# A change to a kernel

A Trainium2 kernel in raw Bass for eight cores. Each change is traced through the code before it is run; then its result is given, and at the end why.

## The inputs

The reference program's inputs, by name, type and shape, before any split over the cores:

~~~text
dense_ctx: float32 [1024, 16]
ids: int32 [1024, 32]
tbl_0: float32 [12500, 64]
tbl_1: float32 [125000, 64]
tbl_2: float32 [1250, 64]
tbl_3: float32 [125000, 64]
tbl_4: float32 [125000, 64]
tbl_5: float32 [1000, 64]
tbl_6: float32 [1250, 64]
tbl_7: float32 [1000, 64]
tbl_8: float32 [1250, 64]
tbl_9: float32 [1250, 64]
tbl_10: float32 [12500, 64]
tbl_11: float32 [1000, 64]
tbl_12: float32 [1000, 64]
tbl_13: float32 [1000, 64]
tbl_14: float32 [12500, 64]
tbl_15: float32 [1250, 64]
tbl_16: float32 [12500, 64]
tbl_17: float32 [1250, 64]
tbl_18: float32 [1250, 64]
tbl_19: float32 [1250, 64]
tbl_20: float32 [1250, 64]
tbl_21: float32 [12500, 64]
tbl_22: float32 [12500, 64]
tbl_23: float32 [1000, 64]
tbl_24: float32 [1000, 64]
tbl_25: float32 [12500, 64]
tbl_26: float32 [1000, 64]
tbl_27: float32 [1000, 64]
tbl_28: float32 [1000, 64]
tbl_29: float32 [1250, 64]
tbl_30: float32 [1250, 64]
tbl_31: float32 [1000, 64]
W_top1: float32 [208, 512]
b_top1: float32 [512]
W_top2: float32 [512, 256]
b_top2: float32 [256]
W_top3: float32 [256, 1]
L0_rec_w0: float32 [128, 1024]
L0_rec_b0: float32 [128]
L0_rec_w1: float32 [128, 2048]
L0_rec_b1: float32 [128]
~~~

## The kernel

This version passes the check below. Parts that the changes do not touch are left out, as marked.

~~~python
from contextlib import ExitStack
import numpy as np
import concourse.bass as bass
from concourse import mybir
F32 = mybir.dt.float32
F32R = mybir.dt.float32r
I32 = mybir.dt.int32
ALU = mybir.AluOpType
ACT = mybir.ActivationFunctionType
AXIS = mybir.AxisListType
CORES = 8
P = 128
FIELDS = 32
DIM = 64
HID = 64
DIRECT = 64
OUT = HID + DIRECT
N = 512
SPT = N // DIM
HALF = FIELDS // 2
GATHERS = FIELDS * SPT // P
X_ROWS = 2 * FIELDS
GROUPS = P // FIELDS
RIGHTS = FIELDS // GROUPS
UNIT = RIGHTS // 2
LEFTS = HID // FIELDS
PLAIN = (0, 0)
SPLIT = ((0, UNIT), (1, 0), (1, UNIT))
NSPLIT = len(SPLIT)
LEFT0_STEP = 4
X_SLOTS = 3
OTHER_SLOTS = 2
STACK_SLOTS = 2
PAIR_TILES = 2
ALONE = 2 * PAIR_TILES
SETS = ((2, 3, 4), (5, 6, 7))
SET_AT = (2, 8)
PAIR_ROWS = HALF * PAIR_TILES
STACK = 3 * PAIR_ROWS
EARLY_GATHERS = 10
EARLY_WRITES = 8
KIND_ALONE = UNIT
KIND_STACK = UNIT + 1
FIRST_KINDS = UNIT + 1
KINDS = FIRST_KINDS + PAIR_TILES
def build(nc, ids, table, w0_pairs, w0_stacks, w1_blocks, W_top1, W_top2, columns, dense, out):
    S = dense.shape[1]
    DENSE = dense.shape[0]
    TILES = S // SPT
    H1, H2 = W_top1.shape[1], W_top2.shape[1]
    M1, M2 = H1 // P, H2 // P
    LOW = DIRECT + DENSE
    assert FIELDS * 2 == HID == DIM and HALF * SPT == P and TILES % PAIR_TILES == 0
    assert M1 == 2 * LEFTS and M2 == 2 and LOW <= P and TILES > EARLY_GATHERS > EARLY_WRITES
    x_dram = nc.dram_tensor("x_rows", (TILES, X_ROWS, N), F32, kind="Internal").ap()
    with ExitStack() as ctx:
        def sb(name, shape, dt=F32):
            return ctx.enter_context(nc.sbuf_tensor(name, shape, dt))
        def ps(name, shape):
            return ctx.enter_context(nc.psum_tensor(name, shape, F32))
        def sem(name):
            return ctx.enter_context(nc.semaphore(name))
# ... lines 63 to 65 left out
        xrot = sb("xrot", [P, X_SLOTS, RIGHTS, N])
        xoth = sb("xoth", [P, OTHER_SLOTS, N])
        xlow = sb("xlow", [P, N])
        xhigh = sb("xhigh", [P, N])
        z0 = sb("z0", [P, UNIT, N])
        za = sb("za", [P, N])
        zq = sb("zq", [P, N])
        zqh = sb("zqh", [P, N], F32R)
        zql = sb("zql", [P, N], F32R)
# ... lines 75 to 79 left out
        sum_low = sb("sum_low", [P, S])
        sum_high = sb("sum_high", [P, S])
        w0 = sb("w0", [P, KINDS, OUT])
        wp = sb("wp", [P, PAIR_TILES, OUT], F32R)
        w1p = sb("w1p", [P, UNIT, OUT])
        w1h = sb("w1h", [P, NSPLIT, UNIT, OUT], F32R)
        w1l = sb("w1l", [P, NSPLIT, UNIT, OUT], F32R)
        cols = sb("cols", [P, columns.shape[1]])
# ... lines 88 to 92 left out
        w1s = flat[:, 2, 0:NSPLIT * UNIT * OUT].rearrange("p (i j o) -> p i j o", i=NSPLIT, j=UNIT)
        w0_st = hA[:, :, :].rearrange("p m s -> p (m s)").rearrange("p (e k o) -> p e k o", e=2, k=PAIR_TILES)
        flat_rows = rows[:, :, :, :].rearrange("p t g d -> p (t g d)")
        wA = flat_rows[:, 0:2 * H1].rearrange("p (k n) -> p k n", k=2)
# ... lines 97 to 102 left out
        y0 = ps("y0", [P, N])
        other = ps("other", [P, N])
        y1 = ps("y1", [P, 2, N])
        left = ps("left", [P, 2, LEFTS, N])
        topA = left[:, :, :, :].rearrange("p s l n -> p (s l) n")
        ids_in = sem("ids_in")
        rows_known = sem("rows_known")
        gathered = [sem(f"gathered{t}") for t in range(TILES)]
        x_written = [sem(f"x_written{t}") for t in range(TILES)]
        w0_in = sem("w0_in")
        cols_in = sem("cols_in")
        w1_in = [sem(f"w1_in{i}") for i in range(2)]
        w1p_in = sem("w1p_in")
        top_in = sem("top_in")
        w0_stack_in = sem("w0_stack_in")
        w0_folded = sem("w0_folded")
        stack_folded = sem("stack_folded")
        wp_high = sem("wp_high")
        wp_low = sem("wp_low")
        w1_high = sem("w1_high")
        w1_low = sem("w1_low")
# ... lines 124 to 127 left out
        other_ready = sem("other_ready")
        alone_in = [sem(f"alone_in{t}") for t in range(ALONE)]
        alone_made = sem("alone_made")
        set_in = sem("set_in")
        set_made = sem("set_made")
        set_high = sem("set_high")
        set_low = sem("set_low")
        stack_in = [sem(f"stack_in{s}") for s in range(STACK_SLOTS)]
        left_ready = [sem(f"left_ready{i}") for i in range(LEFTS)]
        z0_made = sem("z0_made")
        plain_made = sem("plain_made")
        z_made = [sem(f"z_made{i}") for i in range(NSPLIT)]
# ... lines 140 to 146 left out
        direct_summed = sem("direct_summed")
# ... lines 148 to 156 left out
        X_LOADS = GROUPS * 16
        OTHER_LOADS = GROUPS * 16
        STACK_LOADS = 3 * 16
        LEFT_PARTS = (2, 4)
        LOWER, UPPER = range(GROUPS // 2), range(GROUPS // 2, GROUPS)
        LAST = TILES - 1
        block = ctx.enter_context(nc.Block())
        def at_least(eng, s, value):
            if value > 0:
                eng.wait_ge(s, value)
        def view(ap, offset, dims):
            return bass.AP(ap.tensor, ap.offset + offset, [list(ap.ap[0])] + [list(d) for d in dims])
        def x_rows(t, row, dims):
            return bass.AP(x_dram.tensor, x_dram.offset + (t * X_ROWS + row) * N, [list(d) for d in dims])
        def set_pairs_before(k):
            return sum(len(s) for s in SETS[:k])
        def first_loads(t):
            return (t // X_SLOTS + (1 if t % X_SLOTS else 0)) * X_LOADS
        def second_loads(t):
            return (t // X_SLOTS + 1) * X_LOADS
        def load_x(eng, t, halves, groups=range(GROUPS)):
            s = t % X_SLOTS
            for h in halves:
                for g in groups:
                    src = x_rows(t, RIGHTS * g + UNIT * h, [[N, FIELDS], [1, UNIT * N]])
                    eng.dma_start(
                        xrot[FIELDS * g:FIELDS * (g + 1), s, UNIT * h:UNIT * (h + 1), :].rearrange("p j n -> p (j n)"),
                        src).then_inc((x_second_in if h else x_first_in)[s], 16)
        def load_start(eng, h, groups):
            n = UNIT // 2
            for g in groups:
                src = x_rows(0, RIGHTS * g + n * h, [[N, FIELDS], [1, n * N]])
                eng.dma_start(xrot[FIELDS * g:FIELDS * (g + 1), 0, n * h:n * (h + 1), :].rearrange("p j n -> p (j n)"),
                              src).then_inc(x_start_in[h], 16)
        def load_alone(eng, t):
            g = FIELDS * t
            for part, row in ((xlow, 0), (xhigh, HALF)):
                eng.dma_start(part[g:g + FIELDS, :],
                              x_rows(t, row, [[N, FIELDS], [1, N]])).then_inc(alone_in[t], 16)
        def write_x(eng, t, copy):
            dst = x_rows(t, copy * FIELDS, [[DIM, P], [HALF * N, GATHERS], [1, DIM]])
            eng.dma_start(dst, rows[:, t, :, :]).then_inc(x_written[t], 16)
        def load_other(eng, t, groups=range(GROUPS)):
            for g in groups:
                eng.dma_start(xoth[FIELDS * g:FIELDS * (g + 1), t % OTHER_SLOTS, :],
                              x_rows(t, LEFT0_STEP * g, [[N, FIELDS], [1, N]])).then_inc(other_in[t % OTHER_SLOTS], 16)
        @block.gpsimd
        def _(pool):
            pool.wait_ge(ids_in, 16)
            nc.gpsimd.tensor_tensor(
                table_rows[:].rearrange("p (t g) -> p t g", g=GATHERS),
                id_base[:, 0:GATHERS * TILES].rearrange("p (t g) -> p t g", g=GATHERS),
                view(id_base[:], GATHERS * TILES, [[0, TILES], [1, GATHERS]]),
                ALU.add).then_inc(rows_known, 1)
            pool.wait_ge(rows_known, 1)
            def gather(t, g):
                n = GATHERS * t + g
                pool.indirect_dma_start(
                    out=rows[:, t, g, :], out_offset=None, in_=table,
                    in_offset=bass.IndirectOffsetOnAxis(ap=table_rows[:, n:n + 1], axis=0),
                ).then_inc(gathered[t], 16)
            def low1(i, t):
                pool.wait_ge(z_high[i], t + 1)
                at_least(pool, low_done[i], t)
                nc.gpsimd.tensor_tensor(zl[:, i, :, :], z[:, i, :, :], zh[:, i, :, :].bitcast(F32),
                                        ALU.subtract).then_inc(z_low[i], 1)
            for t in range(EARLY_GATHERS):
                for g in range(GATHERS):
                    gather(t, g)
            for t in range(TILES):
                low1(0, t)
                if t + EARLY_GATHERS < TILES:
                    gather(t + EARLY_GATHERS, 0)
                if t < LAST:
                    low1(1, t)
                if t + EARLY_GATHERS < TILES:
                    gather(t + EARLY_GATHERS, 1)
                if t < LAST - 1:
                    low1(2, t)
        @block.sync
        def _(sp):
            sp.dma_start(id_base[:], ids).then_inc(ids_in, 16)
            def load_set(k):
                for m, n in enumerate(SETS[k]):
                    g = PAIR_ROWS * m
                    both = [[N, HALF], [X_ROWS * N, PAIR_TILES], [1, N]]
                    sp.dma_start(xlow[g:g + PAIR_ROWS, :], x_rows(PAIR_TILES * n, 0, both)).then_inc(set_in, 16)
                    sp.dma_start(xhigh[g:g + PAIR_ROWS, :], x_rows(PAIR_TILES * n, HALF, both)).then_inc(set_in, 16)
            def stack_pair(n):
                k = next(k for k, s in enumerate(SETS) if n in s)
                g = PAIR_ROWS * SETS[k].index(n)
                s = n % STACK_SLOTS
                sp.wait_ge(set_high, k + 1)
                sp.wait_ge(set_low, k + 1)
                if n > SETS[0][0] + 1:
                    sp.wait_ge(l0_done, PAIR_TILES * (n - 1))
                for part, source in enumerate((zqh, zqh, zql)):
                    sp.dma_start(zps[PAIR_ROWS * part:PAIR_ROWS * (part + 1), s, :].bitcast(F32),
                                 source[g:g + PAIR_ROWS, :].bitcast(F32)).then_inc(stack_in[s], 16)
            sp.wait_ge(gathered[0], 16 * GATHERS)
            write_x(sp, 0, 0)
            sp.wait_ge(gathered[1], 16 * GATHERS)
            write_x(sp, 1, 0)
            sp.wait_ge(x_written[0], 32)
            load_other(sp, 0, LOWER)
            load_start(sp, 0, LOWER)
            load_start(sp, 1, LOWER)
            load_alone(sp, 0)
            load_x(sp, 0, [1], LOWER)
            sp.wait_ge(x_written[1], 32)
            load_other(sp, 1, LOWER)
            load_x(sp, 1, [0], LOWER)
            load_alone(sp, 1)
            for t in range(2, 4):
                sp.wait_ge(gathered[t], 16 * GATHERS)
                for copy in range(2):
                    write_x(sp, t, copy)
            load_x(sp, 1, [1])
            sp.wait_ge(x_written[2], 32)
            sp.wait_ge(other_ready, 1)
            load_other(sp, 2)
            load_alone(sp, 2)
            load_x(sp, 2, [0])
            sp.wait_ge(x_written[3], 32)
            load_alone(sp, 3)
            load_x(sp, 2, [1])
            for t in range(4, EARLY_WRITES):
                sp.wait_ge(gathered[t], 16 * GATHERS)
                for copy in range(2):
                    write_x(sp, t, copy)
            for t in range(TILES):
                if t + EARLY_WRITES < TILES:
                    sp.wait_ge(gathered[t + EARLY_WRITES], 16 * GATHERS)
                    for copy in range(2):
                        write_x(sp, t + EARLY_WRITES, copy)
                if t + 1 in SET_AT:
                    k = SET_AT.index(t + 1)
                    for m in SETS[k]:
                        for u in range(PAIR_TILES * m, PAIR_TILES * (m + 1)):
                            sp.wait_ge(x_written[u], 32)
                    if k:
                        sp.wait_ge(set_made, k)
                    else:
                        sp.wait_ge(alone_made, ALONE)
                    load_set(k)
                n = t // PAIR_TILES + 1
                if t % PAIR_TILES == 0 and ALONE <= PAIR_TILES * n < TILES:
                    stack_pair(n)
                if t + X_SLOTS < TILES:
                    u = t + X_SLOTS
                    sp.wait_ge(x_written[u], 32)
                    sp.wait_ge(other_ready, u - OTHER_SLOTS + 1)
                    load_other(sp, u)
                    sp.wait_ge(z_made[NSPLIT - 1], t + 1)
                    load_x(sp, u, range(2))
                if t == TILES - X_SLOTS:
                    for u in range(TILES):
                        sp.wait_ge(x_written[u], 32)
                    sp.dma_start(sum_low[DIRECT:LOW, :], dense).then_inc(top_in, 16)
                    sp.dma_start(wA[0:LOW, 0, :], W_top1[0:LOW, :]).then_inc(top_in, 16)
                    sp.dma_start(wA[:, 1, :], W_top1[LOW:LOW + OUT, :]).then_inc(top_in, 16)
                    sp.dma_start(wB, W_top2.rearrange("(m p) n -> p m n", p=P)).then_inc(top_in, 16)
            sp.wait_ge(y_ready, 1)
            sp.dma_start(out.rearrange("b a -> a b"), yrow[0:1, :]).then_inc(y_out, 16)
            sp.wait_ge(y_out, 16)
        @block.scalar
        def _(act):
            def place_other(t):
                act.wait_ge(other_in[t % OTHER_SLOTS], (t // OTHER_SLOTS + 1) * OTHER_LOADS)
                at_least(act, z0_made, 2 * t)
                nc.scalar.activation(other[:], xoth[:, t % OTHER_SLOTS, :], ACT.Copy).then_inc(other_ready, 1)
            def hidden_out(t, i):
                act.wait_ge(l0_done, t + 1)
                at_least(act, z_made[0 if i == 0 else NSPLIT - 1], t - 1)
                pieces = ((0, 0, HID), (HID, 0, HID)) if i == 0 else tuple(
                    (FIELDS * g, FIELDS * (1 - g % 2), FIELDS) for g in range(GROUPS))
                for dst, h, n in pieces:
                    nc.scalar.activation(left[dst:dst + n, t % 2, i, :], y0[DIRECT + h:DIRECT + h + n, :], ACT.Relu,
                                         bias=bias0[DIRECT + h:DIRECT + h + n, :]).then_inc(left_ready[i], 1)
            def direct_out(t):
                act.wait_ge(l0_done, t + 1)
                nc.scalar.activation(y0[0:DIRECT, :], y0[0:DIRECT, :], ACT.Relu,
                                     bias=bias0[0:DIRECT, :]).then_inc(direct_relu, 1)
            def last_out(t):
                act.wait_ge(low_done[NSPLIT - 1], t + 1)
                nc.scalar.activation(y1[:, t % 2, :], y1[:, t % 2, :], ACT.Relu, bias=bias1).then_inc(last_relu, 1)
            def round1(i, t):
                act.wait_ge(z_made[i], t + 1)
                at_least(act, high_done[i], t)
                at_least(act, z_low[i], t)
                nc.scalar.activation(zh[:, i, :, :], z[:, i, :, :], ACT.Copy).then_inc(z_high[i], 1)
            def round_set(k):
                act.wait_ge(set_made, k + 1)
                if k:
                    for s in range(STACK_SLOTS):
                        used = [n for n in range(SETS[0][0], SETS[k][0]) if n % STACK_SLOTS == s]
                        act.wait_ge(stack_in[s], len(used) * STACK_LOADS)
                rows_of = slice(0, PAIR_ROWS * len(SETS[k]))
                nc.scalar.activation(zqh[rows_of, :], zq[rows_of, :], ACT.Copy).then_inc(set_high, 1)
            def round_weights(units):
                act.wait_ge(w1_in[0 if units.start == 0 else 1], 16)
                nc.scalar.activation(w1h[:, units, :, :], w1s[:, units, :, :], ACT.Copy).then_inc(w1_high, 1)
            act.wait_ge(ids_in, 16)
            nc.scalar.activation(hB[:, 0, 0:1], id_base[:, 0:1].bitcast(F32), ACT.Copy)
            act.dma_start(w0_ab, w0_pairs).then_inc(w0_in, 16)
            act.wait_ge(gathered[0], 16 * GATHERS)
            write_x(act, 0, 1)
            act.wait_ge(gathered[1], 16 * GATHERS)
            write_x(act, 1, 1)
            act.wait_ge(x_written[0], 32)
            load_other(act, 0, UPPER)
            load_start(act, 0, UPPER)
            load_start(act, 1, UPPER)
            load_x(act, 0, [1], UPPER)
            act.dma_start(w1p[:], w1_blocks[:, 0, :, :]).then_inc(w1p_in, 16)
            act.dma_start(w1s[:, 0, :, :], w1_blocks[:, 1, :, :]).then_inc(w1_in[0], 16)
            act.dma_start(cols[:], columns).then_inc(cols_in, 16)
            place_other(0)
            act.wait_ge(x_written[1], 32)
            load_other(act, 1, UPPER)
            load_x(act, 1, [0], UPPER)
            act.dma_start(w1s[:, 1:, :, :], w1_blocks[:, 2:, :, :]).then_inc(w1_in[1], 16)
            act.dma_start(w0_st, w0_stacks).then_inc(w0_stack_in, 16)
            round_weights(slice(0, 1))
            act.wait_ge(cols_in, 16)
            hidden_out(0, 0)
            hidden_out(0, 1)
            direct_out(0)
            round_weights(slice(1, NSPLIT))
            for t in range(TILES):
                round1(0, t)
                if t == 0:
                    place_other(1)
                    act.wait_ge(stack_folded, 1)
                    nc.scalar.activation(wp[0:STACK, :, :], w0[0:STACK, KIND_STACK:KINDS, :],
                                         ACT.Copy).then_inc(wp_high, 1)
                if t:
                    last_out(t - 1)
                if t in SET_AT:
                    round_set(SET_AT.index(t))
                round1(1, t)
                if t + 1 < TILES:
                    hidden_out(t + 1, 0)
                round1(2, t)
                if t + 1 < TILES:
                    hidden_out(t + 1, 1)
                    direct_out(t + 1)
                if t + 2 < TILES:
                    place_other(t + 2)
            last_out(LAST)
            for m in range(0, M1, 2):
                act.wait_ge(hA_mm, m + 1)
# ... lines 409 to 414 left out
            act.wait_ge(y_mm, 1)
            nc.scalar.activation(yrow[0:1, :], y1[0:1, 0, 0:S], ACT.Copy).then_inc(y_ready, 1)
        @block.vector
        def _(dve):
            def low_weights(units):
                dve.wait_ge(w1_high, 1 if units.start == 0 else 2)
                nc.vector.tensor_tensor(w1l[:, units, :, :], w1s[:, units, :, :], w1h[:, units, :, :].bitcast(F32),
                                        ALU.subtract).then_inc(w1_low, 1)
            def low_stack():
                dve.wait_ge(wp_high, 1)
                mine = slice(PAIR_ROWS, 2 * PAIR_ROWS)
                nc.vector.tensor_tensor(wp[mine, :, :], w0[mine, KIND_STACK:KINDS, :], wp[mine, :, :].bitcast(F32),
                                        ALU.subtract).then_inc(wp_low, 1)
            def products0(t, halves=range(2)):
                s = t % X_SLOTS
                if t:
                    dve.wait_ge(x_first_in[s], first_loads(t))
                else:
                    dve.wait_ge(x_start_in[halves[0]], X_LOADS)
                dve.wait_ge(other_ready, t + 1)
                at_least(dve, l0_done, t)
                n = UNIT // 2 * len(halves)
                mine = slice(halves[0] * UNIT // 2, halves[0] * UNIT // 2 + n)
                nc.vector.tensor_tensor(z0[:, mine, :], view(other[:], 0, [[0, n], [1, N]]),
                                        xrot[:, s, mine, :], ALU.mult).then_inc(z0_made, len(halves))
            def products_alone(tiles):
                for t in tiles:
                    dve.wait_ge(alone_in[t], 32)
                mine = slice(FIELDS * tiles[0], FIELDS * (tiles[-1] + 1))
                nc.vector.tensor_tensor(za[mine, :], xlow[mine, :], xhigh[mine, :], ALU.mult).then_inc(alone_made, len(tiles))
            def products_set(k):
                dve.wait_ge(set_in, 32 * set_pairs_before(k + 1))
                if k:
                    dve.wait_ge(set_high, k)
                    dve.wait_ge(set_low, k)
                mine = slice(0, PAIR_ROWS * len(SETS[k]))
                nc.vector.tensor_tensor(zq[mine, :], xlow[mine, :], xhigh[mine, :], ALU.mult).then_inc(set_made, 1)
            def low_set(k):
                dve.wait_ge(set_high, k + 1)
                if k:
                    for s in range(STACK_SLOTS):
                        used = [n for n in range(SETS[0][0], SETS[k][0]) if n % STACK_SLOTS == s]
                        dve.wait_ge(stack_in[s], len(used) * STACK_LOADS)
                mine = slice(0, PAIR_ROWS * len(SETS[k]))
                nc.vector.tensor_tensor(zql[mine, :], zq[mine, :], zqh[mine, :].bitcast(F32),
                                        ALU.subtract).then_inc(set_low, 1)
            def operands(unit, t):
                i, first = unit
                s = t % X_SLOTS
                dve.wait_ge(left_ready[i], (t + 1) * LEFT_PARTS[i])
                if first:
                    dve.wait_ge(x_second_in[s], second_loads(t))
                elif t:
                    dve.wait_ge(x_first_in[s], first_loads(t))
                else:
                    for h in range(2):
                        dve.wait_ge(x_start_in[h], X_LOADS)
                return view(left[:, t % 2, i, :], 0, [[0, UNIT], [1, N]]), xrot[:, s, first:first + UNIT, :]
            def products_plain(t, halves):
                n = UNIT // halves
                hidden, x = operands(PLAIN, t)
                at_least(dve, plain_done, t)
                for h in range(halves):
                    mine = slice(n * h, n * (h + 1))
                    nc.vector.tensor_tensor(zp[:, mine, :], hidden[:, mine, :], x[:, mine, :],
                                            ALU.mult).then_inc(plain_made, 2 // halves)
            def products1(i, t):
                hidden, x = operands(SPLIT[i], t)
                at_least(dve, z_low[i], t)
                nc.vector.tensor_tensor(z[:, i, :, :], hidden, x, ALU.mult).then_inc(z_made[i], 1)
            def low1(i, t):
                dve.wait_ge(z_high[i], t + 1)
                at_least(dve, low_done[i], t)
                nc.vector.tensor_tensor(zl[:, i, :, :], z[:, i, :, :], zh[:, i, :, :].bitcast(F32),
                                        ALU.subtract).then_inc(z_low[i], 1)
            def sum_direct(t):
                dve.wait_ge(direct_relu, t + 1)
                nc.vector.reduce_sum(sum_low[0:DIRECT, t * SPT:(t + 1) * SPT],
                                     y0[0:DIRECT, :].rearrange("p (a d) -> p a d", d=DIM),
                                     axis=AXIS.X).then_inc(direct_summed, 1)
            def sum_last(t):
                dve.wait_ge(last_relu, t + 1)
                nc.vector.reduce_sum(sum_high[:, t * SPT:(t + 1) * SPT],
                                     y1[:, t % 2, :].rearrange("p (a d) -> p a d", d=DIM),
                                     axis=AXIS.X).then_inc(last_summed, 1)
            dve.wait_ge(w0_in, 16)
            nc.vector.tensor_tensor(w0[:, 0:FIRST_KINDS, :], w0_ab[:, 0, :, :], w0_ab[:, 1, :, :], ALU.add).then_inc(w0_folded, 1)
            dve.wait_ge(w0_folded, 1)
            nc.vector.tensor_copy(w0[0:FIELDS, 0, :], w0_ab[0:FIELDS, 0, 0, :]).then_inc(w0_folded, 1)
            for half in range(2):
                products0(0, [half])
            products_alone([0])
            low_weights(slice(0, 1))
            for t in range(TILES):
                products_plain(t, 1 if t else 2)
                products1(0, t)
                if t == 0:
                    low_weights(slice(1, NSPLIT))
                    dve.wait_ge(w0_stack_in, 16)
                    nc.vector.tensor_tensor(w0[:, KIND_STACK:KINDS, :], w0_st[:, 0, :, :], w0_st[:, 1, :, :],
                                            ALU.add).then_inc(stack_folded, 1)
                    products_alone([1])
                sum_direct(t)
                if t == 1:
                    products_alone([2, 3])
                if t + 1 < TILES:
                    products0(t + 1)
                if t == 0:
                    low_stack()
                if t == LAST:
                    low1(2, t - 1)
                products1(1, t)
                if t in SET_AT:
                    products_set(SET_AT.index(t))
                if t and t < LAST:
                    sum_last(t - 1)
                if t == 0:
                    dve.wait_ge(w1_low, 2)
                products1(2, t)
                if t in SET_AT:
                    low_set(SET_AT.index(t))
            sum_last(LAST - 1)
            low1(1, LAST)
            low1(2, LAST)
            sum_last(LAST)
            for m in range(1, M1, 2):
                dve.wait_ge(hA_mm, m + 1)
                nc.vector.tensor_scalar(hA[:, m, :], topA[:, m, 0:S], biasA[:, m:m + 1], 0.0, op0=ALU.add,
                                        op1=ALU.max).then_inc(hA_ready[1], 1)
        @block.tensor
        def _(pe):
            def layer0(t):
                if t:
                    for i in range(LEFTS):
                        pe.wait_ge(left_ready[i], t * LEFT_PARTS[i])
                    pe.wait_ge(direct_summed, t)
                for j in range(UNIT):
                    pe.wait_ge(z0_made, 2 * t + j * 2 // UNIT + 1)
                    nc.tensor.matmul(y0[:], w0[:, j, :], z0[:, j, :], start=(j == 0), stop=False)
                if t < ALONE:
                    pe.wait_ge(alone_made, t + 1)
                    mine = slice(FIELDS * t, FIELDS * t + HALF)
                    mm = nc.tensor.matmul(y0[:], w0[mine, KIND_ALONE, :], za[mine, :], start=False, stop=True)
                else:
                    n = t // PAIR_TILES
                    s = n % STACK_SLOTS
                    pe.wait_ge(stack_in[s], len([m for m in range(SETS[0][0], n + 1) if m % STACK_SLOTS == s]) * STACK_LOADS)
                    mm = nc.tensor.matmul(y0[:], wp[0:STACK, t % PAIR_TILES, :], zps[0:STACK, s, :], start=False, stop=True)
                mm.then_inc(l0_done, 1)
            def layer1_plain(t):
                at_least(pe, last_summed, t - 1)
                for j in range(UNIT):
                    pe.wait_ge(plain_made, 2 * t + j * 2 // UNIT + 1)
                    mm = nc.tensor.matmul(y1[:, t % 2, :], w1p[:, j, :], zp[:, j, :], start=(j == 0), stop=False)
                mm.then_inc(plain_done, 1)
            def layer1_high(i, t):
                pe.wait_ge(z_high[i], t + 1)
                for j in range(UNIT):
                    for w in (w1h, w1l):
                        mm = nc.tensor.matmul(y1[:, t % 2, :], w[:, i, j, :], zh[:, i, j, :], start=False, stop=False)
                mm.then_inc(high_done[i], 1)
            def layer1_low(i, t):
                pe.wait_ge(z_low[i], t + 1)
                for j in range(UNIT):
                    mm = nc.tensor.matmul(y1[:, t % 2, :], w1h[:, i, j, :], zl[:, i, j, :], start=False,
                                          stop=(i == NSPLIT - 1 and j == UNIT - 1))
                mm.then_inc(low_done[i], 1)
            pe.wait_ge(w0_folded, 2)
            layer0(0)
            pe.wait_ge(w1p_in, 16)
            for t in range(TILES):
                layer1_plain(t)
                if t:
                    layer1_low(2, t - 1)
                if t == 0:
                    pe.wait_ge(w1_low, 1)
                layer1_high(0, t)
                if t == ALONE - 1:
                    pe.wait_ge(wp_low, 1)
                if t + 1 < TILES:
                    layer0(t + 1)
                if t == LAST:
                    pe.wait_ge(top_in, 4 * 16)
                    pe.wait_ge(direct_summed, TILES)
                    pe.wait_ge(z_made[NSPLIT - 1], TILES)
                    for m in range(M1):
                        nc.tensor.matmul(topA[:, m, 0:S], wA[0:LOW, 0, m * P:(m + 1) * P], sum_low[0:LOW, :],
                                         start=True, stop=False)
                layer1_low(0, t)
                if t == 0:
                    pe.wait_ge(w1_low, 2)
                layer1_high(1, t)
                layer1_high(2, t)
                layer1_low(1, t)
            layer1_low(2, LAST)
            pe.wait_ge(last_summed, TILES)
            for m in range(M1):
                nc.tensor.matmul(topA[:, m, 0:S], wA[:, 1, m * P:(m + 1) * P], sum_high[:], start=False,
                                 stop=True).then_inc(hA_mm, 1)
            for a in range(M1):
                pe.wait_ge(hA_ready[a % 2], a // 2 + 1)
                for m in range(M2):
                    mm = nc.tensor.matmul((y0 if m else other)[:, 0:S], wB[:, a, m * P:(m + 1) * P], hA[:, a, :],
                                          start=(a == 0), stop=(a == M1 - 1))
                    if a == M1 - 1:
                        mm.then_inc(hB_mm, 1)
            for m in range(M2):
                pe.wait_ge(hB_ready, m + 1)
# ... lines 623 to 625 left out
def pair_fields():
    g, q = (a.reshape(P, 1) for a in np.unravel_index(np.arange(P), (GROUPS, FIELDS)))
    j = np.arange(UNIT).reshape(1, UNIT)
    left = np.broadcast_to((LEFT0_STEP * g + q) % FIELDS, (P, UNIT))
    right = (RIGHTS * g + j + q) % FIELDS
    r, tile = (a.reshape(P, 1) for a in np.unravel_index(np.arange(P) % PAIR_ROWS, (HALF, PAIR_TILES)))
    mine = (tile == np.arange(PAIR_TILES).reshape(1, PAIR_TILES)) & (np.arange(P).reshape(P, 1) < STACK)
    alone = q < HALF
    left = np.concatenate([left, np.where(alone, q, FIELDS), np.where(mine, r, FIELDS)], axis=1)
    right = np.concatenate([right, np.where(alone, q + HALF, FIELDS), np.where(mine, r + HALF, FIELDS)], axis=1)
    return left, right
def kernel(**inputs):
# ... lines 638 to 641 left out
    B = ids.shape[0]
    S = B // CORES
    TILES = S // SPT
# ... lines 645 to 648 left out
    def direct_first(w):
        return np.concatenate([w[HID:], w[:HID]], axis=0)
    w0 = direct_first(a["L0_rec_w0"]).reshape(OUT, FIELDS, FIELDS)
    w0 = np.pad(w0, ((0, 0), (0, 1), (0, 1))).transpose(1, 2, 0)
    left, right = pair_fields()
    both = np.stack([w0[left, right], w0[right, left]], axis=1)
    w0_pairs = np.ascontiguousarray(both[:, :, :FIRST_KINDS])
    w0_stacks = np.ascontiguousarray(both[:, :, FIRST_KINDS:])
# ... lines 657 to 660 left out
    w1_blocks = np.ascontiguousarray(np.stack(units, axis=1))
# ... lines 662 to 664 left out
    columns = np.concatenate([direct_first(a["L0_rec_b0"]).reshape(P, 1), a["L0_rec_b1"].reshape(P, 1),
                              a["b_top1"].reshape(-1, P).T, a["b_top2"].reshape(-1, P).T,
                              a["W_top3"].reshape(-1, P).T], axis=1)
    columns = np.ascontiguousarray(columns)
    maps = []
    for core in range(CORES):
        mine = slice(core * S, (core + 1) * S)
# ... lines 672 to 677 left out
    aps = {name: nc.dram_tensor(name, v.shape, mybir.dt.from_np(v.dtype), kind="ExternalInput").ap()
           for name, v in maps[0].items()}
    out = nc.dram_tensor("out_y", (S, 1), F32, kind="ExternalOutput").ap()
# ... lines 681 to 685 left out
~~~

## The check

Each version is built for the chip and then run in the instruction-level simulator with its race detector on. The run must end, and the outputs must be finite and agree with the reference within bounds. A version can fail by a data race, a semaphore race, a deadlock, NaN or inf, wrong values, a read of memory that it has not written, or a refusal by the build. The simulator fills memory that was never written with NaN and refuses most reads of bytes that still belong to an earlier tile. The race detector takes semaphore waits and drains, with what follows from them, as order. Queue order serves between TensorE's matmuls and transposes, except in the row-tile case below; on another engine it does not order a compute instruction's write after an earlier compute instruction's read, whatever the distance. It also counts as data races, when nothing orders them, two engines on one PSUM bank and 32-partition quadrant, reads included; two matmuls from different row tiles of one tiling mode into one bank and quadrant; and two Pool instructions in which different Q7 cores both read or both write the same 16 partitions, the cores being counted from each operand's start partition. A wait on an engine's compute instruction covers its earlier compute instructions. Most reads of SBUF or PSUM bytes last written under another tensor's name are refused, padding included.

## Change 1, to the kernel above

~~~diff
--- before.py
+++ after.py
@@ -33,12 +33,14 @@
 STACK_SLOTS = 2
 PAIR_TILES = 2
 ALONE = 2 * PAIR_TILES
+ALONE_EARLY = 2
 SETS = ((2, 3, 4), (5, 6, 7))
 SET_AT = (2, 8)
 PAIR_ROWS = HALF * PAIR_TILES
 STACK = 3 * PAIR_ROWS
-EARLY_GATHERS = 10
+EARLY_GATHERS = 12
 EARLY_WRITES = 8
+WARM_BEFORE, WARM_BETWEEN = 8, 3
 KIND_ALONE = UNIT
 KIND_STACK = UNIT + 1
 FIRST_KINDS = UNIT + 1
@@ -68,7 +70,7 @@
         xlow = sb("xlow", [P, N])
         xhigh = sb("xhigh", [P, N])
         z0 = sb("z0", [P, UNIT, N])
-        za = sb("za", [P, N])
+        za = sb("za", [P, 2, N])
         zq = sb("zq", [P, N])
         zqh = sb("zqh", [P, N], F32R)
         zql = sb("zql", [P, N], F32R)
@@ -103,8 +105,8 @@
         y0 = ps("y0", [P, N])
         other = ps("other", [P, N])
         y1 = ps("y1", [P, 2, N])
-        left = ps("left", [P, 2, LEFTS, N])
-        topA = left[:, :, :, :].rearrange("p s l n -> p (s l) n")
+        topA = ps("topA", [P, 2 * LEFTS, N])
+        left = topA[:, 0:LEFTS, :]
         ids_in = sem("ids_in")
         rows_known = sem("rows_known")
         gathered = [sem(f"gathered{t}") for t in range(TILES)]
@@ -117,6 +119,7 @@
         w0_stack_in = sem("w0_stack_in")
         w0_folded = sem("w0_folded")
         stack_folded = sem("stack_folded")
+        zeros_made = sem("zeros_made")
         wp_high = sem("wp_high")
         wp_low = sem("wp_low")
         w1_high = sem("w1_high")
@@ -128,6 +131,7 @@
         other_ready = sem("other_ready")
         alone_in = [sem(f"alone_in{t}") for t in range(ALONE)]
         alone_made = sem("alone_made")
+        alone_late_made = sem("alone_late_made")
         set_in = sem("set_in")
         set_made = sem("set_made")
         set_high = sem("set_high")
@@ -220,18 +224,45 @@
                 at_least(pool, low_done[i], t)
                 nc.gpsimd.tensor_tensor(zl[:, i, :, :], z[:, i, :, :], zh[:, i, :, :].bitcast(F32),
                                         ALU.subtract).then_inc(z_low[i], 1)
+            def products_alone_late():
+                for t in range(ALONE):
+                    pool.wait_ge(alone_in[t], 32)
+                nc.gpsimd.tensor_tensor(za[:, 1, :], xlow[:], xhigh[:], ALU.mult).then_inc(alone_late_made, 1)
+            def products_set(k):
+                pool.wait_ge(set_in, 32 * set_pairs_before(k + 1))
+                if k:
+                    pool.wait_ge(set_high, k)
+                    pool.wait_ge(set_low, k)
+                mine = slice(0, PAIR_ROWS * len(SETS[k]))
+                nc.gpsimd.tensor_tensor(zq[mine, :], xlow[mine, :], xhigh[mine, :], ALU.mult).then_inc(set_made, 1)
+            def low_set(k):
+                pool.wait_ge(set_high, k + 1)
+                if k:
+                    for s in range(STACK_SLOTS):
+                        used = [n for n in range(SETS[0][0], SETS[k][0]) if n % STACK_SLOTS == s]
+                        pool.wait_ge(stack_in[s], len(used) * STACK_LOADS)
+                mine = slice(0, PAIR_ROWS * len(SETS[k]))
+                nc.gpsimd.tensor_tensor(zql[mine, :], zq[mine, :], zqh[mine, :].bitcast(F32),
+                                        ALU.subtract).then_inc(set_low, 1)
             for t in range(EARLY_GATHERS):
                 for g in range(GATHERS):
                     gather(t, g)
+            pool.wait_ge(alone_made, ALONE_EARLY)
             for t in range(TILES):
+                if t in SET_AT:
+                    products_set(SET_AT.index(t))
                 low1(0, t)
                 if t + EARLY_GATHERS < TILES:
                     gather(t + EARLY_GATHERS, 0)
+                if t in SET_AT:
+                    low_set(SET_AT.index(t))
                 if t < LAST:
                     low1(1, t)
                 if t + EARLY_GATHERS < TILES:
                     gather(t + EARLY_GATHERS, 1)
-                if t < LAST - 1:
+                if t == 0:
+                    products_alone_late()
+                if t < LAST:
                     low1(2, t)
         @block.sync
         def _(sp):
@@ -256,7 +287,8 @@
             sp.wait_ge(gathered[0], 16 * GATHERS)
             write_x(sp, 0, 0)
             sp.wait_ge(gathered[1], 16 * GATHERS)
-            write_x(sp, 1, 0)
+            for copy in range(2):
+                write_x(sp, 1, copy)
             sp.wait_ge(x_written[0], 32)
             load_other(sp, 0, LOWER)
             load_start(sp, 0, LOWER)
@@ -264,9 +296,9 @@
             load_alone(sp, 0)
             load_x(sp, 0, [1], LOWER)
             sp.wait_ge(x_written[1], 32)
-            load_other(sp, 1, LOWER)
-            load_x(sp, 1, [0], LOWER)
             load_alone(sp, 1)
+            load_other(sp, 1)
+            load_x(sp, 1, [0])
             for t in range(2, 4):
                 sp.wait_ge(gathered[t], 16 * GATHERS)
                 for copy in range(2):
@@ -276,10 +308,9 @@
             sp.wait_ge(other_ready, 1)
             load_other(sp, 2)
             load_alone(sp, 2)
-            load_x(sp, 2, [0])
             sp.wait_ge(x_written[3], 32)
             load_alone(sp, 3)
-            load_x(sp, 2, [1])
+            load_x(sp, 2, range(2))
             for t in range(4, EARLY_WRITES):
                 sp.wait_ge(gathered[t], 16 * GATHERS)
                 for copy in range(2):
@@ -297,7 +328,8 @@
                     if k:
                         sp.wait_ge(set_made, k)
                     else:
-                        sp.wait_ge(alone_made, ALONE)
+                        sp.wait_ge(alone_made, ALONE_EARLY)
+                        sp.wait_ge(alone_late_made, 1)
                     load_set(k)
                 n = t // PAIR_TILES + 1
                 if t % PAIR_TILES == 0 and ALONE <= PAIR_TILES * n < TILES:
@@ -307,8 +339,12 @@
                     sp.wait_ge(x_written[u], 32)
                     sp.wait_ge(other_ready, u - OTHER_SLOTS + 1)
                     load_other(sp, u)
-                    sp.wait_ge(z_made[NSPLIT - 1], t + 1)
-                    load_x(sp, u, range(2))
+                    sp.wait_ge(plain_made, 2 * (t + 1))
+                    sp.wait_ge(z_made[1], t + 1)
+                    load_x(sp, u, [0])
+                    sp.wait_ge(z_made[0], t + 1)
+                    sp.wait_ge(z_made[2], t + 1)
+                    load_x(sp, u, [1])
                 if t == TILES - X_SLOTS:
                     for u in range(TILES):
                         sp.wait_ge(x_written[u], 32)
@@ -327,11 +363,16 @@
                 nc.scalar.activation(other[:], xoth[:, t % OTHER_SLOTS, :], ACT.Copy).then_inc(other_ready, 1)
             def hidden_out(t, i):
                 act.wait_ge(l0_done, t + 1)
-                at_least(act, z_made[0 if i == 0 else NSPLIT - 1], t - 1)
+                if i == 0:
+                    at_least(act, plain_made, 2 * t)
+                    at_least(act, z_made[0], t)
+                else:
+                    at_least(act, z_made[1], t)
+                    at_least(act, z_made[2], t)
                 pieces = ((0, 0, HID), (HID, 0, HID)) if i == 0 else tuple(
                     (FIELDS * g, FIELDS * (1 - g % 2), FIELDS) for g in range(GROUPS))
                 for dst, h, n in pieces:
-                    nc.scalar.activation(left[dst:dst + n, t % 2, i, :], y0[DIRECT + h:DIRECT + h + n, :], ACT.Relu,
+                    nc.scalar.activation(left[dst:dst + n, i, :], y0[DIRECT + h:DIRECT + h + n, :], ACT.Relu,
                                          bias=bias0[DIRECT + h:DIRECT + h + n, :]).then_inc(left_ready[i], 1)
             def direct_out(t):
                 act.wait_ge(l0_done, t + 1)
@@ -361,23 +402,20 @@
             act.dma_start(w0_ab, w0_pairs).then_inc(w0_in, 16)
             act.wait_ge(gathered[0], 16 * GATHERS)
             write_x(act, 0, 1)
-            act.wait_ge(gathered[1], 16 * GATHERS)
-            write_x(act, 1, 1)
+            act.dma_start(w0_st, w0_stacks).then_inc(w0_stack_in, 16)
+            act.dma_start(w1p[:], w1_blocks[:, 0, :, :]).then_inc(w1p_in, 16)
+            act.dma_start(w1s[:, 0, :, :], w1_blocks[:, 1, :, :]).then_inc(w1_in[0], 16)
+            act.dma_start(cols[:], columns).then_inc(cols_in, 16)
             act.wait_ge(x_written[0], 32)
             load_other(act, 0, UPPER)
             load_start(act, 0, UPPER)
             load_start(act, 1, UPPER)
             load_x(act, 0, [1], UPPER)
-            act.dma_start(w1p[:], w1_blocks[:, 0, :, :]).then_inc(w1p_in, 16)
-            act.dma_start(w1s[:, 0, :, :], w1_blocks[:, 1, :, :]).then_inc(w1_in[0], 16)
-            act.dma_start(cols[:], columns).then_inc(cols_in, 16)
+            act.dma_start(w1s[:, 1:, :, :], w1_blocks[:, 2:, :, :]).then_inc(w1_in[1], 16)
+            round_weights(slice(0, 1))
+            act.wait_ge(stack_folded, 1)
+            nc.scalar.activation(wp[0:STACK, :, :], w0[0:STACK, KIND_STACK:KINDS, :], ACT.Copy).then_inc(wp_high, 1)
             place_other(0)
-            act.wait_ge(x_written[1], 32)
-            load_other(act, 1, UPPER)
-            load_x(act, 1, [0], UPPER)
-            act.dma_start(w1s[:, 1:, :, :], w1_blocks[:, 2:, :, :]).then_inc(w1_in[1], 16)
-            act.dma_start(w0_st, w0_stacks).then_inc(w0_stack_in, 16)
-            round_weights(slice(0, 1))
             act.wait_ge(cols_in, 16)
             hidden_out(0, 0)
             hidden_out(0, 1)
@@ -387,22 +425,20 @@
                 round1(0, t)
                 if t == 0:
                     place_other(1)
-                    act.wait_ge(stack_folded, 1)
-                    nc.scalar.activation(wp[0:STACK, :, :], w0[0:STACK, KIND_STACK:KINDS, :],
-                                         ACT.Copy).then_inc(wp_high, 1)
-                if t:
-                    last_out(t - 1)
+                elif t + 2 < TILES:
+                    place_other(t + 2)
                 if t in SET_AT:
                     round_set(SET_AT.index(t))
                 round1(1, t)
+                round1(2, t)
                 if t + 1 < TILES:
                     hidden_out(t + 1, 0)
-                round1(2, t)
-                if t + 1 < TILES:
+                    direct_out(t + 1)
                     hidden_out(t + 1, 1)
-                    direct_out(t + 1)
-                if t + 2 < TILES:
-                    place_other(t + 2)
+                if t == 0:
+                    place_other(2)
+                if t:
+                    last_out(t - 1)
             last_out(LAST)
             for m in range(0, M1, 2):
                 act.wait_ge(hA_mm, m + 1)
@@ -425,6 +461,10 @@
                 mine = slice(PAIR_ROWS, 2 * PAIR_ROWS)
                 nc.vector.tensor_tensor(wp[mine, :, :], w0[mine, KIND_STACK:KINDS, :], wp[mine, :, :].bitcast(F32),
                                         ALU.subtract).then_inc(wp_low, 1)
+            def products_alone(t):
+                dve.wait_ge(alone_in[t], 32)
+                mine = slice(FIELDS * t, FIELDS * (t + 1))
+                nc.vector.tensor_tensor(za[mine, 0, :], xlow[mine, :], xhigh[mine, :], ALU.mult).then_inc(alone_made, 1)
             def products0(t, halves=range(2)):
                 s = t % X_SLOTS
                 if t:
@@ -437,27 +477,6 @@
                 mine = slice(halves[0] * UNIT // 2, halves[0] * UNIT // 2 + n)
                 nc.vector.tensor_tensor(z0[:, mine, :], view(other[:], 0, [[0, n], [1, N]]),
                                         xrot[:, s, mine, :], ALU.mult).then_inc(z0_made, len(halves))
-            def products_alone(tiles):
-                for t in tiles:
-                    dve.wait_ge(alone_in[t], 32)
-                mine = slice(FIELDS * tiles[0], FIELDS * (tiles[-1] + 1))
-                nc.vector.tensor_tensor(za[mine, :], xlow[mine, :], xhigh[mine, :], ALU.mult).then_inc(alone_made, len(tiles))
-            def products_set(k):
-                dve.wait_ge(set_in, 32 * set_pairs_before(k + 1))
-                if k:
-                    dve.wait_ge(set_high, k)
-                    dve.wait_ge(set_low, k)
-                mine = slice(0, PAIR_ROWS * len(SETS[k]))
-                nc.vector.tensor_tensor(zq[mine, :], xlow[mine, :], xhigh[mine, :], ALU.mult).then_inc(set_made, 1)
-            def low_set(k):
-                dve.wait_ge(set_high, k + 1)
-                if k:
-                    for s in range(STACK_SLOTS):
-                        used = [n for n in range(SETS[0][0], SETS[k][0]) if n % STACK_SLOTS == s]
-                        dve.wait_ge(stack_in[s], len(used) * STACK_LOADS)
-                mine = slice(0, PAIR_ROWS * len(SETS[k]))
-                nc.vector.tensor_tensor(zql[mine, :], zq[mine, :], zqh[mine, :].bitcast(F32),
-                                        ALU.subtract).then_inc(set_low, 1)
             def operands(unit, t):
                 i, first = unit
                 s = t % X_SLOTS
@@ -469,7 +488,7 @@
                 else:
                     for h in range(2):
                         dve.wait_ge(x_start_in[h], X_LOADS)
-                return view(left[:, t % 2, i, :], 0, [[0, UNIT], [1, N]]), xrot[:, s, first:first + UNIT, :]
+                return view(left[:, i, :], 0, [[0, UNIT], [1, N]]), xrot[:, s, first:first + UNIT, :]
             def products_plain(t, halves):
                 n = UNIT // halves
                 hidden, x = operands(PLAIN, t)
@@ -497,42 +516,38 @@
                 nc.vector.reduce_sum(sum_high[:, t * SPT:(t + 1) * SPT],
                                      y1[:, t % 2, :].rearrange("p (a d) -> p a d", d=DIM),
                                      axis=AXIS.X).then_inc(last_summed, 1)
+            nc.vector.memset(zq[:], 0.0).then_inc(zeros_made, 1)
             dve.wait_ge(w0_in, 16)
             nc.vector.tensor_tensor(w0[:, 0:FIRST_KINDS, :], w0_ab[:, 0, :, :], w0_ab[:, 1, :, :], ALU.add).then_inc(w0_folded, 1)
             dve.wait_ge(w0_folded, 1)
             nc.vector.tensor_copy(w0[0:FIELDS, 0, :], w0_ab[0:FIELDS, 0, 0, :]).then_inc(w0_folded, 1)
+            dve.wait_ge(w0_stack_in, 16)
+            nc.vector.tensor_tensor(w0[:, KIND_STACK:KINDS, :], w0_st[:, 0, :, :], w0_st[:, 1, :, :],
+                                    ALU.add).then_inc(stack_folded, 1)
             for half in range(2):
                 products0(0, [half])
-            products_alone([0])
+            products_alone(0)
             low_weights(slice(0, 1))
-            for t in range(TILES):
-                products_plain(t, 1 if t else 2)
-                products1(0, t)
-                if t == 0:
-                    low_weights(slice(1, NSPLIT))
-                    dve.wait_ge(w0_stack_in, 16)
-                    nc.vector.tensor_tensor(w0[:, KIND_STACK:KINDS, :], w0_st[:, 0, :, :], w0_st[:, 1, :, :],
-                                            ALU.add).then_inc(stack_folded, 1)
-                    products_alone([1])
-                sum_direct(t)
-                if t == 1:
-                    products_alone([2, 3])
+            low_stack()
+            products_plain(0, 2)
+            products1(0, 0)
+            low_weights(slice(1, NSPLIT))
+            products_alone(1)
+            sum_direct(0)
+            products0(1)
+            products1(1, 0)
+            dve.wait_ge(w1_low, 2)
+            products1(2, 0)
+            for t in range(1, TILES):
                 if t + 1 < TILES:
                     products0(t + 1)
-                if t == 0:
-                    low_stack()
-                if t == LAST:
-                    low1(2, t - 1)
+                sum_direct(t)
+                products1(0, t)
+                if t > 1:
+                    sum_last(t - 2)
+                products_plain(t, 1)
                 products1(1, t)
-                if t in SET_AT:
-                    products_set(SET_AT.index(t))
-                if t and t < LAST:
-                    sum_last(t - 1)
-                if t == 0:
-                    dve.wait_ge(w1_low, 2)
                 products1(2, t)
-                if t in SET_AT:
-                    low_set(SET_AT.index(t))
             sum_last(LAST - 1)
             low1(1, LAST)
             low1(2, LAST)
@@ -552,9 +567,14 @@
                     pe.wait_ge(z0_made, 2 * t + j * 2 // UNIT + 1)
                     nc.tensor.matmul(y0[:], w0[:, j, :], z0[:, j, :], start=(j == 0), stop=False)
                 if t < ALONE:
-                    pe.wait_ge(alone_made, t + 1)
+                    late = t >= ALONE_EARLY
+                    if late:
+                        pe.wait_ge(alone_late_made, 1)
+                    else:
+                        pe.wait_ge(alone_made, t + 1)
                     mine = slice(FIELDS * t, FIELDS * t + HALF)
-                    mm = nc.tensor.matmul(y0[:], w0[mine, KIND_ALONE, :], za[mine, :], start=False, stop=True)
+                    mm = nc.tensor.matmul(y0[:], w0[mine, KIND_ALONE, :], za[mine, 1 if late else 0, :],
+                                          start=False, stop=True)
                 else:
                     n = t // PAIR_TILES
                     s = n % STACK_SLOTS
@@ -579,32 +599,43 @@
                     mm = nc.tensor.matmul(y1[:, t % 2, :], w1h[:, i, j, :], zl[:, i, j, :], start=False,
                                           stop=(i == NSPLIT - 1 and j == UNIT - 1))
                 mm.then_inc(low_done[i], 1)
+            def keep_warm(n):
+                for _ in range(n):
+                    nc.tensor.matmul(y1[:, 1, :], zq[:, 0:OUT], zq[:], start=True, stop=True)
+            pe.wait_ge(zeros_made, 1)
+            pe.wait_ge(x_written[0], 32)
+            keep_warm(WARM_BEFORE)
             pe.wait_ge(w0_folded, 2)
             layer0(0)
+            keep_warm(WARM_BETWEEN)
             pe.wait_ge(w1p_in, 16)
             for t in range(TILES):
+                if t + 1 == ALONE:
+                    pe.wait_ge(wp_low, 1)
+                if t and t + 1 < TILES:
+                    layer0(t + 1)
                 layer1_plain(t)
                 if t:
                     layer1_low(2, t - 1)
                 if t == 0:
                     pe.wait_ge(w1_low, 1)
                 layer1_high(0, t)
-                if t == ALONE - 1:
-                    pe.wait_ge(wp_low, 1)
-                if t + 1 < TILES:
-                    layer0(t + 1)
-                if t == LAST:
-                    pe.wait_ge(top_in, 4 * 16)
-                    pe.wait_ge(direct_summed, TILES)
-                    pe.wait_ge(z_made[NSPLIT - 1], TILES)
-                    for m in range(M1):
-                        nc.tensor.matmul(topA[:, m, 0:S], wA[0:LOW, 0, m * P:(m + 1) * P], sum_low[0:LOW, :],
-                                         start=True, stop=False)
+                if t == 0:
+                    layer0(1)
                 layer1_low(0, t)
                 if t == 0:
                     pe.wait_ge(w1_low, 2)
                 layer1_high(1, t)
                 layer1_high(2, t)
+                if t == LAST:
+                    pe.wait_ge(top_in, 4 * 16)
+                    pe.wait_ge(direct_summed, TILES)
+                    pe.wait_ge(plain_made, 2 * TILES)
+                    for i in range(NSPLIT):
+                        pe.wait_ge(z_made[i], TILES)
+                    for m in range(M1):
+                        nc.tensor.matmul(topA[:, m, 0:S], wA[0:LOW, 0, m * P:(m + 1) * P], sum_low[0:LOW, :],
+                                         start=True, stop=False)
                 layer1_low(1, t)
             layer1_low(2, LAST)
             pe.wait_ge(last_summed, TILES)
~~~

### Trace

1. The diff in order.
   - Constants: `ALONE_EARLY`, 12 early gathers, and the warm counts.
   - `za` gains a plane. `left` becomes banks 0–1 of a four-bank `topA`, with one copy per hidden half.
   - New semaphores `zeros_made` and `alone_late_made`.
   - Pool takes the late alone products, the set products, `low_set`, and `low1(2, LAST-1)`.
   - Sync writes both copies of tile 1, loads tile 1 whole, and reloads `xrot` by halves.
   - Scalar: new `hidden_out` waits; weight DMAs and `wp` rounding moved; loop reordered.
   - Vector: memset of `zq`, reordered start and loop.
   - Tensor: `keep_warm`, `za` plane choice, `layer0` moved up, first top matmuls moved down.

2. Sizes. `SETS` ends at pair 7, so the printed code fits TILES = 16 and S = 128. 16 > 12 > 8 holds in the assert. PSUM is y0 1 + other 1 + y1 2 + topA 4 = 8 banks. `za` adds 2 KiB per partition; the printed large tensors stay well short of the roughly 208 KiB that the Trainium skill calls usable.

3. Single-copy `left`: can `hidden_out(t, 0)` overwrite a half still being read? Its readers are `products_plain` (first half of x) and `products1(0)` (`SPLIT[0] = (0, UNIT)`). The new waits are `plain_made >= 2*t` and `z_made[0] >= t`. For t=1 that is 2 and 1; for t=15, 30 and 15. Half 1 has readers `products1(1)` and `products1(2)`, with waits on `z_made[1]` and `z_made[2]`. Each half is its own bank, so Scalar writing one while Vector reads the other collides nowhere.

4. y0 order. `direct_out` now precedes `hidden_out(..., 1)`, so Vector's `sum_direct` may read y0 rows 0–63 while Scalar reads rows 64–127. These are quadrants 0–1 against 2–3, which the Trainium skill's PSUM page allows at the same time. `layer0(t)` waits for both `left_ready` counts and `direct_summed >= t` before rewriting y0.

5. `xrot` reuse. Sync reloads half 0 after `plain_made >= 2*(t+1)` and `z_made[1] >= t+1`; its readers are `products0(t)`, plain and unit 1. `products0(t)` is earlier on Vector, and a wait covers earlier ones. Half 1 waits for `z_made[0]` and `z_made[2]`. Counts: tile 1 now gets four loads from Sync, 64 on its first semaphore, and `first_loads(1)` is 64. `other_in[1]` gets 64. `x_written[1]` gets two writes, 32.

6. The alone path. Tiles 0 and 1 use plane 0, made by Vector with `alone_made` reaching 2. Pool waits for all four `alone_in` at 32 and fills plane 1 over 128 rows, all loaded. `layer0(2)` and `layer0(3)` wait for `alone_late_made`. `load_set(0)` overwrites `xlow` after both `alone_made >= 2` and `alone_late_made >= 1`, so both readers are finished.

7. Does Pool's `pool.wait_ge(alone_made, ALONE_EARLY)` close a cycle? `products_alone(1)` needs `low_weights(slice(1, NSPLIT))`, hence Scalar's second `round_weights` after `direct_out(0)`, which needs `layer0(0)`. That needs `z0_made`, `alone_made >= 1` and folded weights. None needs a Pool `low1`; the gathers of tiles 0–11 are already issued, and Sync's t=0 needs only gather 8. No cycle.

8. Sets on Pool. At t=2 `products_set(0)` waits `set_in >= 96`; Sync loads it at its t=1 after writing tile 9. Scalar's `round_set(0)` follows `place_other(4)`, whose load Sync issues at t=1 and whose `z0_made >= 8` comes from `products0(3)` at Vector t=2. `low_set(0)` then releases `stack_pair(2)` at Sync t=2, before `layer0(4)` at Tensor t=3. At t=8 `set_in >= 192`; `stack_in` must read 96 and 48, from pairs 2, 4 and 3, the last issued at Sync t=6. `stack_pair(5)` waits for set 1, so no later increment meets that wait. `zq` rewriting waits `set_high` and `set_low` 1. Pool operands all start at partition 0 and use no PSUM, so the same Q7 core serves the same rows.

9. `keep_warm` reads `zq` on all 128 rows: the memset with `zeros_made` writes them first. Could Pool's `products_set(0)` write while these matmuls read? Pool has passed `low1(0, 1)`, which waits `low_done[0] >= 1`; that matmul follows every warm one on the Tensor queue, whose matmuls complete in order by the Trainium skill's TensorE page. It also follows the memset. The warm output is y1 bank 1; `layer1_plain(1)` restarts that bank with `start`, and tile 0 accumulates in bank 0.

10. Scalar and Vector start. Some definitions of staging views are left out (partly left out: kernel). The printed `w1s` fits in plane 2 of `flat`, and `dve.wait_ge(w1_low, 2)` still precedes `products1(2, 0)`, covering a staging overlap there. The moved DMAs add no overwrite of a printed reader. Stack weights: Vector folds after `w0_stack_in`, Scalar rounds after `stack_folded`, `low_stack` waits `wp_high`, and Tensor waits `wp_low` at t=3 before `layer0(4)`. Scalar's wait sits before `place_other(0)`, but the fold precedes `products0(0)`, so it closes.

11. Steady loop, t=5. `products0(6)` needs `other_ready` 7, from Scalar t=4, and `l0_done` 6 from Tensor t=4. `sum_last(3)` needs `last_relu` 4 from `last_out(3)` at Scalar t=4, fed by `layer1_low(2, 3)` at Tensor t=4. `layer1_plain(5)` needs `last_summed >= 4`, from that same `sum_last(3)`, ahead of `products_plain(5)`. At t=1, `place_other(2)` at the end of Scalar t=0 supplies `products0(2)`. No loop of waits appears.

12. The end. Pool makes `low1(2, 14)`; Vector makes `low1(1, 15)` and `low1(2, 15)`, each after `z_high` 16, which follows `z_low >= 15`, so increments from two engines are ordered. The `topA` matmuls overwrite `left` after `plain_made >= 32` and every `z_made[i] >= 16`. Vector reaches those before `sum_last(14)`, and `layer1_low(2, 14)` is already issued, so there is no hang. Later y0 and `other` reuse lies behind these same waits.

13. Weighing. No fault was reached. The riskiest new access is Pool's write into `zq`, which warm matmuls read; `at_least(pool, low_done[i], t)` in `low1(0, 1)` closes it. The single `left` is next, closed by the four waits in `hidden_out`. The forecast is a pass, with remaining doubt in the left-out aliases.

Verdict before the run: it passes the check (chance of passing: 86 in 100).

### Result

The version passed the check. It also gave the right result on a Trainium2 chip.

## Why change 1 passed

A near version failed with a data race:

~~~text
RaceCondition: Serialization hazard (Pool instruction with Q7 core 2 reading SBUF partitions 32-47 then Pool instruction with Q7 core 0 reading SBUF partitions 32-47): the earlier instruction completes at semaphore $104 >= 32 and engine Pool has only waited for $104 >= 0 when the current instruction issues; two Q7 cores both reading, or both writing, the same 16 SBUF partitions at the same time can corrupt data and hang the Pool engine (seen on trn2 hardware). Make the Pool engine wait for the earlier instruction's completion before it issues the current one.
Earlier instruction:
[cut]
~~~

From that version to this one (the hunks that bear on the fault; 11 others are left out):

~~~diff
--- before.py
+++ after.py
@@ -223,17 +225,8 @@
                 nc.gpsimd.tensor_tensor(zl[:, i, :, :], z[:, i, :, :], zh[:, i, :, :].bitcast(F32),
                                         ALU.subtract).then_inc(z_low[i], 1)
-            def products_alone(t):
-                pool.wait_ge(alone_in[t], 32)
-                mine = slice(FIELDS * t, FIELDS * (t + 1))
-                nc.gpsimd.tensor_tensor(za[mine, :], xlow[mine, :], xhigh[mine, :], ALU.mult).then_inc(alone_made, 1)
-            def fold_stack():
-                pool.wait_ge(w0_stack_in, 16)
-                nc.gpsimd.tensor_tensor(w0[:, KIND_STACK:KINDS, :], w0_st[:, 0, :, :], w0_st[:, 1, :, :],
-                                        ALU.add).then_inc(stack_folded, 1)
-            def low_stack():
-                pool.wait_ge(wp_high, 1)
-                mine = slice(PAIR_ROWS, 2 * PAIR_ROWS)
-                nc.gpsimd.tensor_tensor(wp[mine, :, :], w0[mine, KIND_STACK:KINDS, :], wp[mine, :, :].bitcast(F32),
-                                        ALU.subtract).then_inc(wp_low, 1)
+            def products_alone_late():
+                for t in range(ALONE):
+                    pool.wait_ge(alone_in[t], 32)
+                nc.gpsimd.tensor_tensor(za[:, 1, :], xlow[:], xhigh[:], ALU.mult).then_inc(alone_late_made, 1)
             def products_set(k):
                 pool.wait_ge(set_in, 32 * set_pairs_before(k + 1))
@@ -255,5 +248,5 @@
                 for g in range(GATHERS):
                     gather(t, g)
-            products_alone(1)
+            pool.wait_ge(alone_made, ALONE_EARLY)
             for t in range(TILES):
                 if t in SET_AT:
@@ -269,13 +262,7 @@
                     gather(t + EARLY_GATHERS, 1)
                 if t == 0:
-                    products_alone(2)
+                    products_alone_late()
                 if t < LAST:
                     low1(2, t)
-                if t == 0:
-                    products_alone(3)
-                if t == 1:
-                    fold_stack()
-                if t == 2:
-                    low_stack()
         @block.sync
         def _(sp):
@@ -473,4 +457,13 @@
                 nc.vector.tensor_tensor(w1l[:, units, :, :], w1s[:, units, :, :], w1h[:, units, :, :].bitcast(F32),
                                         ALU.subtract).then_inc(w1_low, 1)
+            def low_stack():
+                dve.wait_ge(wp_high, 1)
+                mine = slice(PAIR_ROWS, 2 * PAIR_ROWS)
+                nc.vector.tensor_tensor(wp[mine, :, :], w0[mine, KIND_STACK:KINDS, :], wp[mine, :, :].bitcast(F32),
+                                        ALU.subtract).then_inc(wp_low, 1)
+            def products_alone(t):
+                dve.wait_ge(alone_in[t], 32)
+                mine = slice(FIELDS * t, FIELDS * (t + 1))
+                nc.vector.tensor_tensor(za[mine, 0, :], xlow[mine, :], xhigh[mine, :], ALU.mult).then_inc(alone_made, 1)
             def products0(t, halves=range(2)):
                 s = t % X_SLOTS
@@ -529,12 +522,16 @@
             dve.wait_ge(w0_folded, 1)
             nc.vector.tensor_copy(w0[0:FIELDS, 0, :], w0_ab[0:FIELDS, 0, 0, :]).then_inc(w0_folded, 1)
+            dve.wait_ge(w0_stack_in, 16)
+            nc.vector.tensor_tensor(w0[:, KIND_STACK:KINDS, :], w0_st[:, 0, :, :], w0_st[:, 1, :, :],
+                                    ALU.add).then_inc(stack_folded, 1)
             for half in range(2):
                 products0(0, [half])
-            dve.wait_ge(alone_in[0], 32)
-            nc.vector.tensor_tensor(za[0:FIELDS, :], xlow[0:FIELDS, :], xhigh[0:FIELDS, :], ALU.mult).then_inc(alone_made, 1)
+            products_alone(0)
+            low_weights(slice(0, 1))
+            low_stack()
             products_plain(0, 2)
-            low_weights(slice(0, 1))
             products1(0, 0)
             low_weights(slice(1, NSPLIT))
+            products_alone(1)
             sum_direct(0)
             products0(1)
~~~

The easiest place to break is a Pool compute operand that starts above partition 0. Its Q7 cores count from that start, and consecutive Pool instructions do not hold the cores in step. Both points decide the case: the first is a stated fact of the check, the second is in the Trainium skill's GPSIMD page.

The near version ran `products_alone(1)` on Pool right after the early gathers, with `mine = slice(FIELDS * t, FIELDS * (t + 1))`, rows 32-63, so core 0 reads 32-47. The earlier instruction completes at 32. Pool's printed compute instructions add 1 each and none brings its semaphore to 32; the second 16-count increment of a `gathered[t]` does, so it is a gather, whose core 2 reads rows 32-47 of `table_rows`. Pool had waited for 0 of it. The message is cut before it prints either instruction, so the tile is unnamed. `low_stack` at t == 2, also on rows 32-63 and after a gather, would fit the same text; `products_alone(1)` comes first in Pool's order, and both left Pool in the repair.

In this version Pool's compute starts at partition 0: `za[:, 1, :], xlow[:], xhigh[:]` spans all 128 rows, and `products_set` and `low_set` use `slice(0, ...)`. The 32-row products run as `nc.vector.tensor_tensor(za[mine, 0, :], ...)`. `low_stack`, which also starts at row 32, moved to Vector; on Pool it would have shared the hazard (not run alone).

The trace in hindsight. The forecast was right. Step 8 decided it, with "Pool operands all start at partition 0": that is the property the near version lacked, though the trace did not set Pool's compute beside the gathers.

Steps 2 and 10 leaned partly on left-out lines: the space estimate, and the staging view `flat` under `w1s`. The pass settles those aliases for the check. The single-copy `left` and the `zq` reads of `keep_warm`, named riskiest in step 13, hold as the trace closed them.

To carry over. When work moves onto Pool, take each operand's start partition and compare which Q7 core reads or writes each 16 rows with the Pool instructions before it, indirect gathers included. Where they differ, look for a wait on the earlier instruction's completion.
